# A change to a kernel

A Trainium2 kernel in Tile for eight cores. Each change is traced through the code before it is run; then its result is given, and at the end why.

## The reference

~~~python
import numpy as np
import jax
import jax.numpy as jnp
def _softmax(x, axis=-1):
    return jax.nn.softmax(x, axis=axis)
def _gelu(x):
    return jax.nn.gelu(x, approximate=True)
def _silu(x):
    return jax.nn.silu(x)
def _sigmoid(x):
    return jax.nn.sigmoid(x)
def _layernorm(x, axis=-1, eps=1e-05):
    m = jnp.mean(x, axis=axis, keepdims=True)
    v = jnp.var(x, axis=axis, keepdims=True)
    return (x - m) / jnp.sqrt(v + eps)
def _scatter_add(tgt, idx, src, axis=0):
    return tgt.at[idx].add(src)
def _segment_sum(src, seg, n):
    return jax.ops.segment_sum(src, seg, n)
kernel_name = 'mk_prb_d1_jaxref_r4_e54384'
def setup_float32(seed: int=0):
    np.random.seed(seed)
    _w = jnp.asarray
    def _L0_attn_setup():
        import jax, jax.numpy as jnp
        import numpy as np
        NUM_HEADS = 16
        ROPE_BASE = 10000.0
        def _rotate_half(x):
            xr = x.reshape(*x.shape[:-1], -1, 2)
            x1, x2 = (xr[..., 0], xr[..., 1])
            return jnp.stack((-x2, x1), axis=-1).reshape(x.shape)
        def _rope(x):
            hd = x.shape[-1]
            n = x.shape[-2]
            inv_freq = 1.0 / ROPE_BASE ** (jnp.arange(0, hd, 2, dtype=jnp.float32) / hd)
            freqs = jnp.outer(jnp.arange(n, dtype=jnp.float32), inv_freq)
            freqs = jnp.repeat(freqs, 2, axis=-1)
            return x * jnp.cos(freqs) + _rotate_half(x) * jnp.sin(freqs)
        key = jax.random.key(0)
        k0, k1, k2 = jax.random.split(key, 3)
        B, N, D = (2, 512, 256)
        X = jax.random.normal(k0, (B, N, D), jnp.float32)
        Wqkv = jax.random.normal(k1, (D, 3 * D), jnp.float32) * D ** (-0.5)
        Wout = jax.random.normal(k2, (D, D), jnp.float32) * D ** (-0.5)
        bout = jnp.zeros((D,), jnp.float32)
        return {'X': X, 'Wqkv': Wqkv, 'Wout': Wout, 'bout': bout}
    _L0_attn_in = _L0_attn_setup()
    def _L0_ffn_setup():
        import jax, jax.numpy as jnp
        import numpy as np
        NUM_TRUE = 8
        NUM_NULL = 2
        NUM_EXPERTS = NUM_TRUE + NUM_NULL
        TOP_K = 2
        key = jax.random.key(0)
        k0, k1, k2 = jax.random.split(key, 3)
        B, S, D = (4, 512, 256)
        inputs = jax.random.normal(k0, (B, S, D), dtype=jnp.float32)
        gate_w = jax.random.normal(k1, (NUM_EXPERTS, D), dtype=jnp.float32) * 0.02
        gate_b = jnp.zeros((NUM_EXPERTS,), dtype=jnp.float32)
        expert_w = jax.random.normal(k2, (NUM_TRUE, D, D), dtype=jnp.float32) * 0.02
        expert_b = jnp.zeros((NUM_TRUE, D), dtype=jnp.float32)
        return {'inputs': inputs, 'gate_w': gate_w, 'gate_b': gate_b, 'expert_w': expert_w, 'expert_b': expert_b}
    _L0_ffn_in = _L0_ffn_setup()
    _d = {'L0_attn_X': _L0_attn_in['X'], 'L0_attn_Wqkv': _L0_attn_in['Wqkv'], 'L0_attn_Wout': _L0_attn_in['Wout'], 'L0_attn_bout': _L0_attn_in['bout'], 'L0_ffn_gate_w': _L0_ffn_in['gate_w'], 'L0_ffn_gate_b': _L0_ffn_in['gate_b'], 'L0_ffn_expert_w': _L0_ffn_in['expert_w'], 'L0_ffn_expert_b': _L0_ffn_in['expert_b']}
    _x0 = _d['L0_attn_X']
    _d['L0_attn_X'] = jax.random.normal(jax.random.fold_in(jax.random.key(0), 1), (2, 2048, 256), dtype=_x0.dtype)
    del _x0
    return _d
def reference_float32(L0_attn_X, L0_attn_Wqkv, L0_attn_Wout, L0_attn_bout, L0_ffn_gate_w, L0_ffn_gate_b, L0_ffn_expert_w, L0_ffn_expert_b):
    def _L0_attn_ref(X, Wqkv, Wout, bout):
        import jax, jax.numpy as jnp
        import numpy as np
        NUM_HEADS = 16
        ROPE_BASE = 10000.0
        def _rotate_half(x):
            xr = x.reshape(*x.shape[:-1], -1, 2)
            x1, x2 = (xr[..., 0], xr[..., 1])
            return jnp.stack((-x2, x1), axis=-1).reshape(x.shape)
        def _rope(x):
            hd = x.shape[-1]
            n = x.shape[-2]
            inv_freq = 1.0 / ROPE_BASE ** (jnp.arange(0, hd, 2, dtype=jnp.float32) / hd)
            freqs = jnp.outer(jnp.arange(n, dtype=jnp.float32), inv_freq)
            freqs = jnp.repeat(freqs, 2, axis=-1)
            return x * jnp.cos(freqs) + _rotate_half(x) * jnp.sin(freqs)
        B, N, D = X.shape
        H = NUM_HEADS
        hd = D // H
        scale = hd ** (-0.5)
        qkv = X @ Wqkv
        q, k, v = jnp.split(qkv, 3, axis=-1)
        def to_heads(t):
            return t.reshape(B, N, H, hd).transpose(0, 2, 1, 3)
        Q, K, V = (to_heads(q), to_heads(k), to_heads(v))
        Q = _rope(Q)
        K = _rope(K)
        scores = jnp.einsum('bhnd,bhmd->bhnm', Q, K) * scale
        causal = jnp.tril(jnp.ones((N, N), dtype=bool))
        scores = jnp.where(causal, scores, -jnp.inf)
        attn = jax.nn.softmax(scores, axis=-1)
        out = jnp.einsum('bhnm,bhmd->bhnd', attn, V)
        out = out.transpose(0, 2, 1, 3).reshape(B, N, D)
        return out @ Wout + bout
    def _L0_ffn_ref(inputs, gate_w, gate_b, expert_w, expert_b):
        import jax, jax.numpy as jnp
        import numpy as np
        NUM_TRUE = 8
        NUM_NULL = 2
        NUM_EXPERTS = NUM_TRUE + NUM_NULL
        TOP_K = 2
        D = inputs.shape[-1]
        x = inputs.reshape(-1, D)
        gate_logits = x @ gate_w.T + gate_b
        gate_probs = jax.nn.softmax(gate_logits, axis=-1)
        weights, selected = jax.lax.top_k(gate_probs, TOP_K)
        true_mask = selected < NUM_TRUE
        true_weights = weights * true_mask
        denom = true_weights.sum(axis=-1, keepdims=True)
        denom = jnp.where(denom > 0, denom, jnp.ones_like(denom))
        norm_w = (true_weights / denom).astype(x.dtype)
        one_hot = jax.nn.one_hot(selected, NUM_EXPERTS, dtype=norm_w.dtype)
        combine_w = jnp.einsum('tk,tke->te', norm_w, one_hot)[:, :NUM_TRUE]
        expert_out = jnp.einsum('td,edh->teh', x, expert_w) + expert_b[None, :, :]
        out = jnp.einsum('te,teh->th', combine_w, expert_out)
        return out.reshape(inputs.shape[:-1] + (out.shape[-1],))
    x = L0_attn_X
    xn = _layernorm(x, axis=-1)
    x = x + _L0_attn_ref(xn, L0_attn_Wqkv, L0_attn_Wout, L0_attn_bout) + _L0_ffn_ref(xn, L0_ffn_gate_w, L0_ffn_gate_b, L0_ffn_expert_w, L0_ffn_expert_b)
    return x
_drawn_inputs = setup_float32
def setup_float32(seed=0):
    import zlib
    import numpy as np
    out = dict(_drawn_inputs(seed))
    spreads = {'L0_attn_bout': (0.0, 0.1), 'L0_ffn_gate_b': (0.0, 0.1), 'L0_ffn_expert_b': (0.0, 0.1)}
    factors = {}
    for name, (base, spread) in spreads.items():
        noise = np.random.default_rng([zlib.crc32(name.encode()), seed]).standard_normal(out[name].shape)
        drawn = base * np.exp(spread * noise) if base else spread * noise
        out[name] = jnp.asarray(drawn.astype(out[name].dtype))
    for name, factor in factors.items():
        out[name] = (out[name] * factor).astype(out[name].dtype)
    return out
def setup_inputs():
    return {k: jnp.asarray(v).astype(jnp.bfloat16) for k, v in setup_float32(0).items()}
def reference(**inputs):
    out = reference_float32(**{k: v.astype(jnp.float32) for k, v in inputs.items()})
    return jax.tree.map(lambda v: v.astype(jnp.bfloat16), out)
~~~

## The kernel

This version passes the check below. Parts that the changes do not touch are left out, as marked.

~~~python
import contextlib
import numpy as np
import ml_dtypes
import concourse.bass as bass
import concourse.tile as tile
from concourse import mybir
F32 = mybir.dt.float32
BF16 = mybir.dt.bfloat16
ALU = mybir.AluOpType
ACTF = mybir.ActivationFunctionType
AX = mybir.AxisListType
N = 2048
D = 256
GROUPS = [list(range(8))]
PIECES = [(0, 512), (512, 512), (1024, 512), (1536, 384), (1920, 128)]
HEAT = 1150
BIG = float(np.float32(3.0e38).astype(ml_dtypes.bfloat16))
LIMIT = (4.0 * 60.0) ** 2
SUBS = [(0, 0, 256), (0, 256, 256), (1, 512, 512), (2, 1024, 512), (3, 1536, 384), (4, 1920, 128)]
def input_shard_spec():
    return {"L0_attn_X": ("core_a", None, None)}
def _tables():
# ... lines 23 to 26 left out
    rope = np.tile(half, (4, 1)).astype(ml_dtypes.bfloat16)
# ... lines 28 to 38 left out
def _plan():
    lanes = []
    for h in range(4):
        lane = [[]]
        full = room = 384
        for si, (pi, q0, qw) in enumerate(SUBS):
            for kb in range((q0 + qw) // 128):
                a = max(q0, 128 * kb)
                while a < q0 + qw:
                    w = min(room, q0 + qw - a)
                    lane[-1].append((pi, h, kb, a, w, full - room))
# ... lines 50 to 54 left out
            if si < 2:
                full = room = (448, 512)[si]
        if not lane[-1]:
            lane.pop()
        lanes.append(lane)
    banks = [lanes[h][r] for r in range(len(lanes[0])) for h in range(4)]
    width = [b[-1][5] + b[-1][4] for b in banks]
    groups, i, odd = [], 0, 0
    while i < len(banks):
        n = 1
        while n < 3 - odd and i + n < len(banks) and width[i + n] == width[i]:
            n += 1
        groups.append((banks[i:i + n], width[i]))
# ... lines 68 to 70 left out
def kernel(tc: tile.TileContext, ins: dict, outs: list) -> None:
    nc = tc.nc
    ET = mybir.EngineType
# ... lines 74 to 85 left out
    scratch = nc.dram_tensor("c_scratch", [8, 512], BF16)
    st = contextlib.ExitStack()
    with st:
        const = st.enter_context(tc.tile_pool(name="const", bufs=1))
        work = st.enter_context(tc.tile_pool(name="work", bufs=2))
        ppool = st.enter_context(tc.tile_pool(name="ppool", bufs=5))
# ... lines 92 to 95 left out
        X = const.tile([128, 16, 256], BF16, name="X")
        xv = x_d[0, :, :].rearrange("(n p) d -> p n d", p=128)
        cst = const.tile([128, 650], BF16, name="cst")
        rope = const.tile([128, N], BF16, name="rope")
        wfull = const.tile([128, 2, 3, 4, 64], BF16, name="wfull")
        warm = const.tile([128, 1], F32, name="warm")
        wsrc = const.tile([128, 512], BF16, name="wsrc")
        VA = const.tile([128, 16, 4, 32], BF16, name="VA")
        woutp = const.tile([128, 4, 256], BF16, name="woutp")
        xo = const.tile([128, 4, 256], BF16, name="xo")
        gw = const.tile([10, 256], BF16, name="gw")
        gb = const.tile([128, 10], BF16, name="gb")
        ebias = const.tile([9, 256], BF16, name="ebias")
        ew = const.tile([128, 8, 2, 256], BF16, name="ew")
# ... lines 110 to 117 left out
        nc.scalar.activation(out=warm[:], in_=warm[:], func=ACTF.Exp)
        ga = nc.scalar.partition_id() % 4
        nc.sync.dma_start(out=cst[:, 256:650], in_=const_dd[:, 256:650])
        nc.sync.dma_start(out=rope[:, 512:1024], in_=rope_dd[:, 512:1024])
        nc.gpsimd.memset(VA[:], 1.0)
        gpool = nc.gpsimd.partition_id() % 4
        nc.vector.memset(woutp[:], 0.0)
        bdve = nc.vector.partition_id() // 4
        osend = [const.tile([128, 2, 512], BF16, name="osend%d" % c) for c in range(3)]
        for c in range(3):
            nc.vector.memset(osend[c][:], 0.0)
        gs = nc.sync.partition_id() % 4
        nc.sync.dma_start(out=xo[:], in_=x_d[0, :, :].rearrange("(c g p) d -> p c g d", g=4, p=128)[:, :, bass.ds(gs, 1), :].squeeze(2))
        nc.sync.dma_start(out=X[:, 8:12, :], in_=xv[:, 8:12, :])
        nc.sync.dma_start(out=gw[:], in_=gw_d[:, :])
# ... lines 133 to 139 left out
        for h in range(4):
            nc.sync.dma_start(out=woutp[32 * h:32 * h + 16, :, :], in_=wo_v[h])
        ident = cst[:, 0:128]
        fold = cst[:, 128:256]
# ... lines 144 to 148 left out
        wps = ps_o.tile([128, 512], F32, name="OT")
        def dummy(n):
            for _ in range(n):
                nc.tensor.matmul(wps[:], lhsT=wsrc[:, 0:128], rhs=wsrc[:], start=True, stop=True)
        dummy(14)
        wqk = const.tile([128, 2, 8, 2, 8, 2], BF16, name="wqk")
        wv = const.tile([128, 2, 64], BF16, name="wv")
        def wslice(s, g):
            return wfull[:, :, s, bass.ds(g, 1), :].squeeze(2)
        def wprep_act(s, g):
            r = wslice(s, g)
            nc.scalar.copy(out=wqk[:, :, 4 * s:4 * s + 4, 0].rearrange("p k h i t -> p k h (i t)"), in_=r.rearrange("p k (h i) -> p k h i", h=4))
            rt = r.rearrange("p k (h i t) -> p k h i t", h=4, t=2)
            nc.scalar.mul(out=wqk[:, :, 4 * s:4 * s + 4, 1, :, 0], in_=rt[:, :, :, :, 1], mul=-1.0)
            nc.scalar.copy(out=wqk[:, :, 4 * s:4 * s + 4, 1, :, 1], in_=rt[:, :, :, :, 0])
        wqk_f = wqk[:].rearrange("p k a b c d -> p k (a b c d)")
        XT = const.tile([128, 2, N], BF16, name="XT")
        QK = const.tile([128, 2, N], BF16, name="QK")
        KT = const.tile([128, N], BF16, name="KT")
        QT = QK[:, 0, :]
        stats = const.tile([128, 16, 6], F32, name="stats")
        mv = const.tile([128, 16, 2], F32, name="mv")
        rstd = const.tile([128, 16], F32, name="rstd")
        nmr = const.tile([128, 16], F32, name="nmr")
        ve = const.tile([128, 16], F32, name="ve")
        mhalf = const.tile([128, 4], F32, name="mhalf")
        nc.vector.memset(mhalf[:], -0.5)
        def rows(i):
            return X[:, i, :]
        def ln_stats(i0, n):
            for i in range(i0, i0 + n):
                nc.vector.bn_stats(out=stats[:, i, :], in_=rows(i))
            for i in range(i0, i0 + n):
                nc.vector.bn_aggr(out=mv[:, i, :], in_=stats[:, i, :])
        def ln_rstd(i0, n):
            nc.vector.tensor_scalar(out=ve[:, i0:i0 + n], in0=mv[:, i0:i0 + n, 1], scalar1=1e-5, scalar2=None, op0=ALU.add)
            nc.gpsimd.tensor_tensor(out=rstd[:, i0:i0 + n], in0=ve[:, i0:i0 + n], in1=mhalf[:, 0:n], op=ALU.pow)
        def ln_dve(i, dst):
            nc.vector.tensor_scalar(out=dst, in0=rows(i), scalar1=mv[:, i, 0:1], scalar2=rstd[:, i:i + 1], op0=ALU.subtract, op1=ALU.mult)
        def ln_pool(i0, n, dst):
            nc.gpsimd.tensor_tensor(out=nmr[:, i0:i0 + n], in0=mv[:, i0:i0 + n, 0], in1=rstd[:, i0:i0 + n], op=ALU.mult)
            nc.gpsimd.tensor_scalar(out=nmr[:, i0:i0 + n], in0=nmr[:, i0:i0 + n], scalar1=-1.0, scalar2=None, op0=ALU.mult)
            for i in range(i0, i0 + n):
                nc.gpsimd.tensor_scalar(out=dst[:, i - i0, :], in0=rows(i), scalar1=rstd[:, i:i + 1], scalar2=nmr[:, i:i + 1], op0=ALU.mult, op1=ALU.add)
        def transposes(src, n):
            tp = ps_m.tile([128, 2, 128 * n], BF16, name="misc")
            for j in range(n):
                for k in range(2):
                    nc.tensor.transpose(tp[:, k, 128 * j:128 * j + 128], src[:, j, 128 * k:128 * k + 128], ident)
            return tp
        def proj(dst, s, t0, tw):
            for k in range(2):
                nc.tensor.matmul(dst, lhsT=wqk_f[:, k, 128 * s:128 * s + 128], rhs=XT[:, k, t0:t0 + tw], start=(k == 0), stop=(k == 1))
        def vproj(n0, n):
            vp = ps_m.tile([128, n, 64], F32, name="misc")
            for j in range(n):
                for k in range(2):
                    nc.tensor.matmul(vp[:, j, :], lhsT=XT[:, k, 128 * (n0 + j):128 * (n0 + j) + 128], rhs=wv[:, k, :], start=(k == 0), stop=(k == 1))
            return vp
        def vcopy(vp, n0, n):
            nc.vector.tensor_copy(out=VA[:, n0:n0 + n, :, 0:16], in_=vp[:].rearrange("p j (h i) -> p j h i", h=4))
        def ropemul(s, ps, t0, tw):
            nc.vector.tensor_tensor(out=QK[:, s, t0:t0 + tw], in0=ps, in1=rope[:, t0:t0 + tw], op=ALU.mult)
        stats_done = [0]
        def stats_gen(n0, xn):
            ln_stats(n0, 2)
            yield 0.95, 0, 1
            ln_stats(n0 + 2, 2)
            ln_rstd(n0, 4)
            ln_pool(n0 + 2, 2, xn[:, 2:4, :])
            stats_done[0] += 1
            yield 1.0, 0, 2
            for j in range(2):
                ln_dve(n0 + j, xn[:, j, :])
            yield 0.5, 0, 1
        def chunk_gen(t0, xn):
            n0, tw = t0 // 128, 512
            for hf in range(2):
                tp = transposes(xn[:, 2 * hf:2 * hf + 2, :], 2)
                nc.vector.tensor_copy(out=XT[:, :, t0 + 256 * hf:t0 + 256 * hf + 256], in_=tp[:])
                yield 0.35, 0.25, 1
            pk = ps_m.tile([128, tw], F32, name="misc")
            proj(pk[:], 1, t0, tw)
            ropemul(1, pk[:], t0, tw)
            yield 0.6, 0.5, 1
            pf = ps_m.tile([128, tw], F32, name="misc")
            nc.tensor.matmul(pf[:], lhsT=fold, rhs=QK[:, 1, t0:t0 + tw], start=True, stop=True)
            nc.vector.tensor_copy(out=KT[:, t0:t0 + tw], in_=pf[:])
            yield 0.6, 0.25, 1
            pq = ps_m.tile([128, tw], F32, name="misc")
            proj(pq[:], 0, t0, tw)
            ropemul(0, pq[:], t0, tw)
            yield 0.6, 0.5, 1
            vp = vproj(n0, 4)
            vcopy(vp, n0, 4)
            yield 0.35, 0.3, 1
        every = {pi: const.tile([128, 8, PIECES[pi][1]], BF16, name="every%d" % pi) for pi in (3, 4)}
        orecv = [const.tile([128, 8, 128], BF16, name="orecv%d" % c) for c in range(3)]
        y_all = [const.tile([128, 8, 256], BF16, name="y_all%d" % c) for c in range(3)]
        f_last = const.tile([128, 8, 256], BF16, name="f_last")
        f_mine = const.tile([128, 4, 256], BF16, name="f_mine")
        turn = [0]
        def next_stream():
            turn[0] += 1
            return "s%d" % (turn[0] % 3)
        def gather(dst, src):
            with tc.collective(replica_groups=GROUPS, shared_outs=[dst], sems=1, stream=next_stream()) as cc:
                (recv,) = cc.sems
                cc.remote_dma_broadcast_einops(dst, src, remote_sem=recv, repeat="R p f -> S p R f")
                cc.wait_inc(recv, 16, acquire=[dst])
        def exchange(dst, src):
            with tc.collective(replica_groups=GROUPS, shared_outs=[dst], sems=1, stream=next_stream()) as cc:
                (recv,) = cc.sems
                cc.remote_dma_broadcast_einops(dst, src, remote_sem=recv, rearrange="R p S f -> S p R f")
                cc.wait_inc(recv, 16, acquire=[dst])
        def finish_gen(pi, osb):
            q0, qw = PIECES[pi]
            nt = qw // 128
            lt = ps_m.tile([128, nt, 4], F32, name="misc")
            for j in range(nt):
                nc.tensor.matmul(lt[:, j, :], lhsT=osb[:, 128 * j:128 * j + 128], rhs=sel, start=True, stop=True)
            rl = work.tile([128, 4, 4, 1], F32, name="rl")
            nc.vector.reciprocal(out=rl[:, 0:nt, :, 0], in_=lt[:])
            rx = work.tile([128, 4, 4, 32], BF16, name="rx")
            nc.vector.tensor_copy(out=rx[:, 0:nt], in_=rl[:, 0:nt].to_broadcast([128, nt, 4, 32]))
            yield 0.6, 0.2, 1
            rb = ps_m.tile([128, 512], F32, name="misc")
            for j in range(nt):
                nc.tensor.matmul(rb[:, 128 * j:128 * j + 128], lhsT=rx[:, j].rearrange("p h i -> p (h i)"), rhs=ident, start=True, stop=True)
            if pi < 3:
                nc.vector.tensor_tensor(out=osend[pi][:, bass.ds(bdve, 1), :].squeeze(1), in0=osb[:], in1=rb[:], op=ALU.mult)
                exchange(orecv[pi][:], osend[pi][:].rearrange("p b (g f) -> p (b g) f", g=4))
            else:
                otn = work.tile([128, 512], BF16, name="otn")
                nc.vector.tensor_tensor(out=otn[:, 0:qw], in0=osb[:, 0:qw], in1=rb[:, 0:qw], op=ALU.mult)
                gather(every[pi][:], otn[:, 0:qw])
            yield 0.6, 0.2, 1
        def own_gen(c):
            while not f_done[0]:
                yield 0, 0, 1
            w = ps_m.tile([128, 256], F32, name="misc")
            for r in range(8):
                nc.tensor.matmul(w[:], lhsT=orecv[c][:, r, :], rhs=woutp[:, r % 4, :], start=(r == 0), stop=(r == 7))
            y = work.tile([128, 256], BF16, name="y_own")
            nc.vector.tensor_tensor(out=y[:], in0=w[:], in1=f_mine[:, c, :], op=ALU.add)
            gather(y_all[c][:], y[:])
            for b in range(2):
                nc.sync.dma_start(out=out_d[b, 512 * c:512 * c + 512, :].rearrange("(g p) d -> p g d", p=128), in_=y_all[c][:, 4 * b:4 * b + 4, :])
            yield 0.35, 0.9, 1
        def out_tile(pi, j, y, w):
            q0, qw = PIECES[pi]
            jc = (q0 + 128 * j) // 128 % 4
            for b in range(2):
                for gg in range(4):
                    nc.tensor.matmul(w[:, b, :], lhsT=every[pi][:, 4 * b + gg, 128 * j:128 * j + 128], rhs=woutp[:, gg, :], start=(gg == 0), stop=(gg == 3))
            nc.vector.tensor_tensor(out=y[:, j], in0=w, in1=f_last[:, jc:jc + 5:4, :], op=ALU.add)
            nc.sync.dma_start(out=out_d[:, q0 + 128 * j:q0 + 128 * j + 128, :].rearrange("b p d -> p b d"), in_=y[:, j])
        def out_gen(pi):
            nt = PIECES[pi][1] // 128
            y = work.tile([128, nt, 2, 256], BF16, name="y%d" % nt)
            for j in range(nt):
                w = ps_m.tile([128, 2, 256], F32, name="misc")
                out_tile(pi, j, y, w[:])
                yield 0.6, 0.9, 1
        def ffn_gen():
            while stats_done[0] < 2:
                yield 0, 0, 1
            mvo = const.tile([128, 4, 2], F32, name="mvo")
            rso = const.tile([128, 4], F32, name="rso")
            nc.gpsimd.tensor_copy(out=mvo[:], in_=mv[:].rearrange("p (c g) s -> p c g s", g=4)[:, :, bass.ds(gpool, 1), :].squeeze(2))
            nc.gpsimd.tensor_copy(out=rso[:], in_=rstd[:].rearrange("p (c g) -> p c g", g=4)[:, :, bass.ds(gpool, 1)].squeeze(2))
            xnT = const.tile([128, 2, 512], BF16, name="xnT")
            xrT = const.tile([128, 2, 512], BF16, name="xrT")
# ... lines 322 to 324 left out
            gp = ps_m.tile([128, 2, 10], BF16, name="misc")
            for k in range(2):
                nc.tensor.transpose(gp[:, k, :], gw[:, 128 * k:128 * k + 128], ident[0:10, 0:10])
            gwT = const.tile([128, 2, 10], BF16, name="gwT")
            nc.vector.tensor_copy(out=gwT[:], in_=gp[:])
            yield 0.1, 0.1, 1
            lp = ps_m.tile([128, 5, 10], F32, name="misc")
# ... lines 332 to 336 left out
            lraw = const.tile([128, 5, 10], F32, name="lraw")
            nc.vector.tensor_copy(out=lraw[:], in_=lp[:])
            lg = const.tile([128, 4, 10], F32, name="lg")
            lm = const.tile([128, 4, 10], F32, name="lm")
            top = const.tile([128, 4, 8], F32, name="top")
            rep = const.tile([128, 4, 10], F32, name="rep")
# ... lines 343 to 345 left out
            pool.tensor_tensor(out=lm[:], in0=lm[:], in1=rso[:].unsqueeze(2).to_broadcast([128, 4, 10]), op=ALU.mult)
            pool.tensor_tensor(out=lg[:], in0=lm[:], in1=gb[:].unsqueeze(1).to_broadcast([128, 4, 10]), op=ALU.add)
            yield 0.1, 0.0, 2
            for j in range(4):
                nc.vector.max(out=top[:, j, :], in_=lg[:, j, :])
            pe = const.tile([128, 4, 10], F32, name="pe")
            pool.tensor_tensor(out=pe[:], in0=lg[:], in1=top[:, :, 0:1].to_broadcast([128, 4, 10]), op=ALU.subtract)
# ... lines 353 to 360 left out
            den = const.tile([128, 4, 1], F32, name="den")
            dz = const.tile([128, 4, 1], F32, name="dz")
            nc.vector.reduce_sum(out=den[:], in_=pe[:, :, 0:8], axis=AX.X)
            nc.vector.scalar_tensor_tensor(out=dz[:], in0=den[:], scalar=0.0, in1=den[:], op0=ALU.is_equal, op1=ALU.add)
            nc.vector.reciprocal(out=dz[:], in_=dz[:])
            cw = const.tile([128, 4, 8], BF16, name="cw")
            pool.tensor_tensor(out=cw[:], in0=pe[:, :, 0:8], in1=dz[:].to_broadcast([128, 4, 8]), op=ALU.mult)
            cT = const.tile([9, 512], BF16, name="cT")
            pool.memset(cT[:], 1.0)
            yield 0.5, 0, 2
            while not done_chunks[0]:
                yield 0, 0, 1
            for k in range(2):
                nc.sync.dma_start(out=xnT[:, k, :].rearrange("p (c t) -> p c t", c=4), in_=XT[:, k, :].rearrange("p (c g t) -> p c g t", c=4, g=4)[:, :, bass.ds(gs, 1), :].squeeze(2))
            cp = ps_m.tile([8, 512], BF16, name="misc")
            for j in range(4):
                nc.tensor.transpose(cp[:, 128 * j:128 * j + 128], cw[:, j, :], ident)
            nc.vector.tensor_copy(out=cT[0:8, :], in_=cp[:])
            nc.sync.dma_start(out=scratch[:, :], in_=cT[0:8, :])
            cb = const.tile([128, 8, 512], BF16, name="cb")
            for e in range(0, 8, 4):
                nc.sync.dma_start(out=cb[:, e:e + 4], in_=scratch[e:e + 4, :].partition_broadcast(128))
            yield 0.35, 0.3, 4
            xs = const.tile([128, 8, 2, 512], BF16, name="xs")
            def scale(j, e0, eng):
                t = slice(128 * j, 128 * j + 128)
                eng.tensor_tensor(out=xs[:, e0:e0 + 4, :, t], in0=xnT[:, :, t].unsqueeze(1).to_broadcast([128, 4, 2, 128]), in1=cb[:, e0:e0 + 4, t].unsqueeze(2).to_broadcast([128, 4, 2, 128]), op=ALU.mult)
            scale(2, 4, pool)
            scale(3, 4, pool)
            scale(0, 0, nc.vector)
            yield 0.6, 0, 1
            for j in range(4):
                fp = ps_m.tile([128, 256], F32, name="misc")
                nc.tensor.matmul(fp[:], lhsT=cT[:, 128 * j:128 * j + 128], rhs=ebias[:], start=True, stop=False)
                for e in range(8):
                    for k in range(2):
                        nc.tensor.matmul(fp[:], lhsT=xs[:, e, k, 128 * j:128 * j + 128], rhs=ew[:, e, k, :], start=False, stop=(e == 7 and k == 1))
                    if e == 1 and j < 2:
                        scale(j, 4, nc.vector)
                    if e == 5 and j < 3:
                        scale(j + 1, 0, nc.vector)
                    yield 0.6 * (e == 1 and j < 2 or e == 5 and j < 3), 0.27, 0
                nc.vector.tensor_tensor(out=f_mine[:, j, :], in0=fp[:], in1=xo[:, j, :], op=ALU.add)
                yield 0.35, 0.0, 1
            gather(f_last[:], f_mine[:, 3, :])
            f_done[0] = True
            yield 0, 0, 1
        flag = const.tile([1, 1], mybir.dt.int32, name="flag")
        bound = const.tile([128, 4, 2], F32, name="bound")
        def guard_gen():
            for c in range(4):
                while c > 1 and chunks_done[0] < c - 1:
                    yield 0, 0, 1
                sq = work.tile([128, 2, 512], BF16, name="sq")
                for t, v in ((0, QK[:, 0, 512 * c:512 * c + 512]), (1, KT[:, 512 * c:512 * c + 512])):
                    nc.vector.tensor_tensor(out=sq[:, t], in0=v, in1=v, op=ALU.mult)
                    yield 0.37, 0, 1
                np_ = ps_m.tile([128, 4, 2, 4], F32, name="misc")
                for j in range(4):
                    for t in range(2):
                        nc.tensor.matmul(np_[:, j, t, :], lhsT=sq[:, t, 128 * j:128 * j + 128], rhs=own, start=True, stop=True)
                nc.vector.reduce_max(out=bound[:, c, :], in_=np_[:].rearrange("p j t h -> p t j h"), axis=AX.XY)
                yield 0.2, 0.25, 1
            bm = const.tile([128, 2], BF16, name="bm")
            nc.vector.reduce_max(out=bm[:], in_=bound[:].rearrange("p c t -> p t c"), axis=AX.X)
            bp = ps_m.tile([1, 2, 128], F32, name="misc")
            for t in range(2):
                nc.tensor.matmul(bp[:, t, :], lhsT=bm[:, t:t + 1], rhs=ident, start=True, stop=True)
            b2 = const.tile([1, 2], F32, name="b2")
            nc.vector.reduce_max(out=b2[:], in_=bp[:], axis=AX.X)
            nc.vector.tensor_scalar(out=flag[:], in0=b2[:, 0:1], scalar1=b2[:, 1:2], scalar2=LIMIT, op0=ALU.mult, op1=ALU.is_gt)
            guard_done[0] = True
            yield 0.5, 0.1, 2
        def true_max_path(g, osbs):
            one = ps_m.tile([128, 512], F32, name="misc")
            lowhot = const.tile([128, 2], F32, name="lowhot")
            nc.vector.tensor_copy(out=lowhot[:], in_=cst[:, 648:650])
            for t0 in range(0, N, 512):
                p = one
                nc.tensor.matmul(p[:], lhsT=fold16, rhs=QT[:, t0:t0 + 512], start=True, stop=True)
                nc.vector.tensor_copy(out=QT[:, t0:t0 + 512], in_=p[:])
                v = KT[:, t0:t0 + 512]
                nc.vector.tensor_scalar(out=v, in0=v, scalar1=lowhot[:, 0:1], scalar2=lowhot[:, 1:2], op0=ALU.mult, op1=ALU.add)
            rowmask = const.tile([128, 3968], BF16, name="rowmask")
            colmask = const.tile([128, 2432], BF16, name="colmask")
            tq = one[:, 0:128]
            nc.tensor.matmul(tq, lhsT=tri, rhs=ident, start=True, stop=True)
            nc.vector.memset(rowmask[:, 0:1920], 0.0)
            nc.vector.tensor_scalar(out=rowmask[:, 1920:2048], in0=tq, scalar1=-BIG, scalar2=None, op0=ALU.add)
            nc.vector.memset(rowmask[:, 2048:3968], -BIG)
            nc.vector.memset(colmask[:, 0:384], -BIG)
            nc.vector.tensor_scalar(out=colmask[:, 384:512], in0=tri, scalar1=-BIG, scalar2=None, op0=ALU.add)
            nc.vector.memset(colmask[:, 512:2432], 0.0)
            mrow = const.tile([128, 4, 32], BF16, name="mrow")
            nc.vector.memset(mrow[:], 0.0)
            sm = const.tile([128, 512], F32, name="sm")
            mx = const.tile([128, 4, 4], F32, name="mx")
            m = const.tile([128, 4], F32, name="m")
            ptmp = const.tile([128, 512], BF16, name="ptmp")
            qi = const.tile([128, 128], BF16, name="qi")
            ki = const.tile([128, 128], BF16, name="ki")
            vi = const.tile([128, 4, 32], BF16, name="vi")
            with tc.For_i(0, 16) as i:
                nc.vector.tensor_copy(out=qi[:], in_=QT[:, bass.ds(i * 128, 128)])
                for h in range(4):
                    r = slice(32 * h, 32 * h + 32)
                    for c in range(4):
                        p = one
                        nc.tensor.matmul(p[:], lhsT=qi[r, :], rhs=KT[r, 512 * c:512 * c + 512], start=True, stop=True)
                        nc.vector.tensor_tensor(out=sm[:], in0=p[:], in1=rowmask[:, bass.ds(1920 + 512 * c - i * 128, 512)], op=ALU.add)
                        nc.vector.reduce_max(out=mx[:, h, c:c + 1], in_=sm[:], axis=AX.X)
                nc.vector.reduce_max(out=m[:], in_=mx[:], axis=AX.X)
                nc.vector.tensor_scalar(out=mrow[:, :, 16], in0=m[:], scalar1=-1.0, scalar2=None, op0=ALU.mult)
                p = one[:, 0:128]
                nc.tensor.matmul(p, lhsT=mrow[:].rearrange("p h i -> p (h i)"), rhs=ident, start=True, stop=True)
                v = QT[:, bass.ds(i * 128, 128)]
                nc.vector.tensor_tensor(out=v, in0=v, in1=p, op=ALU.add)
            OT = ps_o.tile([128, 512], F32, name="OT")
            for pi in osbs:
                q0 = PIECES[pi][0]
                nc.tensor.matmul(OT[:], lhsT=wsrc[:, 0:128], rhs=wsrc[:], start=True, stop=False, skip_group_check=True)
                with tc.For_i(0, q0 // 128 + 4) as kb:
                    nc.vector.tensor_copy(out=ki[:], in_=KT[:, bass.ds(kb * 128, 128)])
                    nc.vector.tensor_copy(out=vi[:], in_=VA[:, bass.ds(kb, 1), :, :].squeeze(1))
                    for h in range(4):
                        r = slice(32 * h, 32 * h + 32)
                        p = one
                        nc.tensor.matmul(p[:], lhsT=ki[r, :], rhs=QT[r, q0:q0 + 512], start=True, stop=True)
                        nc.vector.tensor_tensor(out=sm[:], in0=p[:], in1=colmask[:, bass.ds(384 + q0 - kb * 128, 512)], op=ALU.add)
                        nc.scalar.activation(out=ptmp[:], in_=sm[:], func=ACTF.Exp, scale=0.25)
# ... lines 491 to 493 left out
            def scores(dst, bank):
                for (pi, h, kb, a, w, off) in bank:
                    nc.tensor.matmul(dst[:, off:off + w], lhsT=KT[32 * h:32 * h + 32, 128 * kb:128 * kb + 128], rhs=QT[32 * h:32 * h + 32, a:a + w], start=True, stop=True)
# ... lines 497 to 525 left out
        def fill(g):
            banks, width = groups[g]
            S = ps_s.tile([128, 3 - g % 2, 512], F32, name="S%d" % (g % 2))
            for si in range(max(len(b) for b in banks)):
                for bi, bank in enumerate(banks):
                    if si >= len(bank):
                        continue
                    (pi, h, kb, a, w, off) = bank[si]
                    nc.tensor.matmul(S[:, bi, off:off + w], lhsT=KT[32 * h:32 * h + 32, 128 * kb:128 * kb + 128], rhs=QT[32 * h:32 * h + 32, a:a + w], start=True, stop=True)
            S_t[g] = S
        def expo(g):
            banks, width = groups[g]
            P = ppool.tile([128, 3 - g % 2, 512], BF16, name="P%d" % (g % 2))
            nb = len(banks)
            nc.scalar.activation(out=P[:, 0:nb, 0:width], in_=S_t.pop(g)[:, 0:nb, 0:width], func=ACTF.Exp, scale=0.25)
            P_t[g] = P
        def mask(g):
            banks, width = groups[g]
            P = P_t[g]
            diag = [[off for (pi, h, kb, a, w, off) in bank if a == 128 * kb] for bank in banks]
            bi, nb, cost = 0, len(banks), 0.0
            while bi < nb:
                e = bi + 1
                while e < nb and diag[e] == diag[bi]:
                    e += 1
                for o in diag[bi]:
                    v = P[:, bi:e, o:o + 128]
                    nc.vector.tensor_tensor(out=v, in0=v, in1=tri.unsqueeze(1).to_broadcast([128, e - bi, 128]), op=ALU.min)
                    cost += 0.06 + 0.07 * (e - bi)
                bi = e
            return cost
        cur = {"pi": 0, "OT": None, "pos": 0}
        def pv(g):
            lanes = [[], [], [], []]
            while cur["pos"] < len(units):
                pi, gi, si, bi, u = units[cur["pos"]]
                if row_end[si_row(u)] > g or pi != cur["pi"]:
                    break
                lanes[u[1]].append(units[cur["pos"]])
                cur["pos"] += 1
            batch = [lane[i] for i in range(max(map(len, lanes))) for lane in lanes if i < len(lane)]
            for pi, gi, si, bi, u in batch:
                if cur["OT"] is None:
                    cur["OT"] = ps_o.tile([128, 512], F32, name="OT")
                (_, h, kb, a, w, off) = u
                c0 = a - PIECES[pi][0]
                seen = done.get((pi, h), 0)
                nc.tensor.matmul(cur["OT"][32 * h:32 * h + 32, c0:c0 + w], lhsT=VA[:, kb, h, :], rhs=P_t[gi][:, bi, off:off + w], start=(seen == 0), stop=(seen + 1 == total[pi, h]), tile_position=(0, 32 * h), skip_group_check=True)
                done[pi, h] = seen + 1
                left[pi] -= 1
            pi = cur["pi"]
            if pi < len(PIECES) and left[pi] == 0:
                qw = PIECES[pi][1]
                osb = work.tile([128, 512], BF16, name="osb", bufs=3)
                nc.vector.tensor_copy(out=osb[:, 0:qw], in_=cur["OT"][:, 0:qw])
                cur["pi"] += 1
                cur["OT"] = None
                return pi, osb
            return None
# ... lines 585 to 587 left out
        xnA, xnB, xnC, xnD = [work.tile([128, 2, 256], BF16, name="xn" + c) for c in "ABCD"]
        def norm2(i0, xn):
            for j in range(2):
                ln_dve(i0 + j, xn[:, j, :])
        def xt_act(xn, t0):
            tp = transposes(xn, 2)
            nc.scalar.copy(out=XT[:, :, t0:t0 + 256], in_=tp[:])
        ln_stats(0, 2)
        ln_rstd(0, 2)
        ln_stats(2, 2)
        ln_rstd(2, 2)
        norm2(0, xnA)
        xt_act(xnA, 0)
        norm2(2, xnB)
        xt_act(xnB, 256)
        SA = ps_s.tile([128, 3, 512], F32, name="S0")
        SQ = ps_s.tile([128, 2, 512], F32, name="S1")
        proj(SA[:, 0, 0:256], 1, 0, 256)
        proj(SQ[:, 0, 0:256], 0, 0, 256)
        ln_stats(4, 2)
        ln_rstd(4, 2)
        ropemul(1, SA[:, 0, 0:256], 0, 256)
        ropemul(0, SQ[:, 0, 0:256], 0, 256)
        dummy(2)
        nc.tensor.matmul(SA[:, 1, 0:256], lhsT=fold, rhs=QK[:, 1, 0:256], start=True, stop=True)
        nc.scalar.copy(out=KT[:, 0:256], in_=SA[:, 1, 0:256])
        KB = ps_m.tile([128, 256], F32, name="misc")
# ... lines 615 to 621 left out
        FB = ps_m.tile([128, 256], F32, name="misc")
        nc.tensor.matmul(FB[:], lhsT=fold, rhs=QK[:, 1, 256:512], start=True, stop=True)
        nc.scalar.copy(out=KT[:, 256:512], in_=FB[:])
        fill(1)
        expo(1)
        xt_act(xnC, 512)
        ln_stats(6, 2)
        ln_rstd(6, 2)
        dummy(2)
        fill(2)
        def kq(t0):
            for s_ in (1, 0):
                p = ps_m.tile([128, 256], F32, name="misc")
                proj(p[:], s_, t0, 256)
                ropemul(s_, p[:], t0, 256)
        def fold_act(t0):
            p = ps_m.tile([128, 256], F32, name="misc")
            nc.tensor.matmul(p[:], lhsT=fold, rhs=QK[:, 1, t0:t0 + 256], start=True, stop=True)
            nc.scalar.copy(out=KT[:, t0:t0 + 256], in_=p[:])
        kq(512)
        norm2(6, xnD)
        expo(2)
        dummy(1)
        fold_act(512)
        xt_act(xnD, 768)
        fill(3)
        expo(3)
        dummy(1)
# ... lines 650 to 652 left out
        fold_act(768)
        mask(1)
        fill(4)
        vcopy(vproj(4, 4), 4, 4)
        mask(2)
        active = []
        done_chunks, f_done = [False], [False]
        def add(gen, slot, wait=0):
            active.append([gen, slot + wait])
        def zip_gen(a, b):
            for r in a:
                yield r
                yield next(b)
            yield from b
        xn2 = work.tile([128, 4, 256], BF16, name="xn2")
        xn3 = work.tile([128, 4, 256], BF16, name="xn3")
        def seq(a, b):
            yield from a
            yield 0, 0, 1
            yield from b
        c2 = seq(stats_gen(8, xn2), chunk_gen(1024, xn2))
        c3 = chunk_gen(1536, xn3)
        ffn = ffn_gen()
        need = {2: c2, 3: c3}
        add(c2, 4)
        add(stats_gen(12, xn3), 6)
        add(c3, 12)
        guard = guard_gen()
        chunks_done, guard_done, chunk_set = [0], [False], set()
        add(guard, 14)
        add(ffn, 10)
        def finished(gen):
            if gen in (c2, c3):
                chunk_set.add(2 if gen is c2 else 3)
                chunks_done[0] = len(chunk_set)
                done_chunks[0] = len(chunk_set) == 2
        def force(gen):
            for _ in gen:
                pass
            active[:] = [a for a in active if a[0] is not gen]
            finished(gen)
        def heat(n):
            w = PIECES[cur["pi"]][1]
            while n > 0:
                m = min(n, w)
                nc.tensor.matmul(cur["OT"][:, 0:m], lhsT=wsrc[:, 0:128], rhs=wsrc[:, 0:m], start=False, stop=False, skip_group_check=True)
                n -= m
        cols_of = [sum(u[4] for bank in banks for u in bank) / 4 for banks, w in groups]
        window = [0.0, 0.0]
        G = len(groups)
        pending, checked = {}, False
        dve = pe_t = last_slot = 0.0
        held = False
        for g in range(4, G + 1):
            if not checked and cur["OT"] is None and guard_done[0]:
                checked = True
                unsafe = nc.values_load(flag[:], min_val=0, max_val=1)
                with tc.If(unsafe > 0):
                    true_max_path(g, pending)
                for pi in pending:
                    add(finish_gen(pi, pending[pi]), g + 1 + pi)
                    add(own_gen(pi), g + 8 + pi)
            if g + 1 < G:
                for c in {u[3] // 512 for bank in groups[g + 1][0] for u in bank}:
                    if c in need:
                        force(need.pop(c))
                fill(g + 1)
            if g < G:
                expo(g)
            slot = 0.05 + 0.427 * (len(groups[g][0]) if g < G else 1)
            dve = max(0.0, dve - last_slot) + mask(g - 1)
            pe_t = max(0.0, pe_t - last_slot) + 0.3
            last_slot = slot
            f = None
            before = cur["pos"]
            if g >= G - 4 or g % 2 == 0 or held:
                before = cur["pos"]
                f = pv(g - 2 if g < G - 1 else g - 1)
                pe_t += (0.11 + 0.045 * (cur["pos"] - before)) if cur["pos"] > before else 0.0
                held = f is not None
            if f is not None:
                if not checked:
                    pending[f[0]] = f[1]
                elif f[0] < 3:
                    add(finish_gen(*f), g + 4)
                    add(own_gen(f[0]), g + 12)
                else:
                    active.insert(0, [finish_gen(*f), g + 1])
                dve += 0.6
            cols = sum(t[4][4] for t in units[before:cur["pos"]]) / 4 + (cols_of[g + 1] if g + 1 < G else 0)
            switched = False
            for item in list(active):
                while item[1] <= g and dve < slot + 0.2 and pe_t < slot + 0.15:
                    try:
                        d, p, wait = next(item[0])
                        dve += d
                        cols += 1900 * p
                        pe_t += p + 0.11 * (p > 0 and not switched)
                        switched = switched or p > 0
                        item[1] = g + wait
                    except StopIteration:
                        active.remove(item)
                        finished(item[0])
                        break
            lack = 3 * HEAT - sum(window) - cols
            if lack > 64 and g < G - 1 and cur["OT"] is not None and all(done.get((cur["pi"], h), 0) for h in range(4)):
                n = min(1024, int(lack / 64) * 64)
                heat(n)
                cols += n
            window = [window[1], cols]
        while active:
            force(active[0][0])
        while cur["pi"] < len(PIECES):
            f = pv(G)
            force(finish_gen(*f))
        for pi in (3, 4):
            force(out_gen(pi))
~~~

## The check

Each version is built for the chip and then run in the instruction-level simulator with its race detector on. The run must end, and the outputs must be finite and agree with the reference within bounds. A version can fail by a data race, a semaphore race, a deadlock, NaN or inf, wrong values, a read of memory that it has not written, or a refusal by the build. The simulator fills memory that was never written with NaN and refuses most reads of bytes that still belong to an earlier tile. Tile gives a tile its slot at its first write; tiles of one tag take their slots in the order in which the code first writes them, while other ready work may be reordered; a deadlock over slots is found when the kernel is built. The race detector takes semaphore waits and drains, with what follows from them, as order. Queue order serves between TensorE's matmuls and transposes, except in the row-tile case below; on another engine it does not order a compute instruction's write after an earlier compute instruction's read, whatever the distance. It also counts as data races, when nothing orders them, two engines on one PSUM bank and 32-partition quadrant, reads included; two matmuls from different row tiles of one tiling mode into one bank and quadrant; and two Pool instructions in which different Q7 cores both read or both write the same 16 partitions, the cores being counted from each operand's start partition. A wait on an engine's compute instruction covers its earlier compute instructions. Most reads of SBUF or PSUM bytes last written under another tensor's name are refused, padding included.

## Change 1, to the kernel above

~~~diff
--- before.py
+++ after.py
@@ -380,7 +380,7 @@
             cb = const.tile([128, 8, 512], BF16, name="cb")
             for e in range(0, 8, 4):
                 nc.sync.dma_start(out=cb[:, e:e + 4], in_=scratch[e:e + 4, :].partition_broadcast(128))
-            yield 0.35, 0.3, 4
+            yield 0.35, 0.3, 7
             xs = const.tile([128, 8, 2, 512], BF16, name="xs")
             def scale(j, e0, eng):
                 t = slice(128 * j, 128 * j + 128)
@@ -627,6 +627,7 @@
         xt_act(xnC, 512)
         ln_stats(6, 2)
         ln_rstd(6, 2)
+        ln_stats(8, 2)
         dummy(2)
         fill(2)
         def kq(t0):
@@ -640,6 +641,11 @@
             nc.scalar.copy(out=KT[:, t0:t0 + 256], in_=p[:])
         kq(512)
         norm2(6, xnD)
+        ln_stats(10, 2)
+        ln_rstd(8, 4)
+        xn2 = work.tile([128, 4, 256], BF16, name="xn2")
+        ln_pool(8, 4, xn2)
+        stats_done[0] += 1
         expo(2)
         dummy(1)
         fold_act(512)
@@ -664,23 +670,18 @@
                 yield r
                 yield next(b)
             yield from b
-        xn2 = work.tile([128, 4, 256], BF16, name="xn2")
         xn3 = work.tile([128, 4, 256], BF16, name="xn3")
-        def seq(a, b):
-            yield from a
-            yield 0, 0, 1
-            yield from b
-        c2 = seq(stats_gen(8, xn2), chunk_gen(1024, xn2))
+        c2 = chunk_gen(1024, xn2)
         c3 = chunk_gen(1536, xn3)
         ffn = ffn_gen()
         need = {2: c2, 3: c3}
         add(c2, 4)
         add(stats_gen(12, xn3), 6)
-        add(c3, 12)
+        add(c3, 11)
         guard = guard_gen()
         chunks_done, guard_done, chunk_set = [0], [False], set()
         add(guard, 14)
-        add(ffn, 10)
+        add(ffn, 8)
         def finished(gen):
             if gen in (c2, c3):
                 chunk_set.add(2 if gen is c2 else 3)
~~~

### Trace

1. The hunks in order.
 - `yield 0.35, 0.3, 4` becomes `7` in `ffn_gen`, after the `cb` loads: host-side slot count only.
 - `ln_stats(8, 2)` is added after `ln_rstd(6, 2)`: reads X[:, 8:10], writes `stats` and `mv` columns 8-9.
 - After `norm2(6, xnD)`: `ln_stats(10, 2)`, `ln_rstd(8, 4)`, tile `xn2` (work, [128,4,256] BF16), `ln_pool(8, 4, xn2)`, and `stats_done[0] += 1`.
 - The later `xn2` line, `seq` and the generator `stats_gen(8, xn2)` go; `c2` is a bare `chunk_gen(1024, xn2)` at slot 4.
 - `add(c3, 12)` becomes 11, `add(ffn, 10)` becomes 8.

2. Are the inputs of the new prelude statistics written? `nc.sync.dma_start(out=X[:, 8:12, :], in_=xv[:, 8:12, :])` is issued far above, and Tile makes the VectorE reader wait for it. The call sites are legal: `mhalf[:, 0:n]` with n=4 is its full width, and `ve`, `rstd` and `nmr` take columns 8-11, which no other call uses. Closed.

3. Is `ln_pool(8, 4, xn2)` sound? `dst[:, i - i0, :]` gives rows 0-3 of `xn2` for i = 8..11, so all four rows are written, where formerly rows 0-1 came from `ln_dve`. Every operand is SBUF and starts at partition 0, so each Q7 core stays on its own 16 partitions; the Trainium skill's GPSIMD page limits the stale-read hazard between cores to partitions that a different core wrote. `x*rstd - mean*rstd` equals `(x-mean)*rstd` up to rounding. Closed by the loop `for i in range(i0, i0 + n)`.

4. Does removing `stats_gen(8, xn2)` lose a count or a wait? Its `stats_done[0] += 1` is replaced in the prelude, so `while stats_done[0] < 2` in `ffn_gen` still opens once `stats_gen(12, xn3)` has run its `ln_rstd`. `seq` has no other printed user. `finished` still compares with the new `c2`. Closed.

5. Does `c3` at 11 still follow the writes of `xn3`? `stats_gen(12, xn3)` writes rows 2-3 by `ln_pool` in its second step, which ends `yield 1.0, 0, 2`; rows 0-1 are written by `ln_dve` only in its third step. `chunk_gen` starts with `transposes(xn[:, 2 * hf:2 * hf + 2, :], 2)` at hf=0, that is rows 0-1. Nothing but slot numbers ties the two generators, so the budget loop has to be run.

6. The groups. Part of `_plan` is left out; the printed fields fix the lane rows as widths 384, 448, 448, then 512. With `n < 3 - odd` and a break where width changes, and with the alternation that `3 - g % 2` requires: g0 row0 h0-2; g1 row0 h3; g2 row1 h0-2; g3 row1 h3 + row2 h0; g4 row2 h1-3; g5 row3 h0-1; g6 row3 h2-3 + row4 h0; g7 row4 h1-2; g8 row4 h3 + row5 h0-1; g9 row5 h2-3; g10 row6 h0-2. From g4 to g11, the slot is 1.331 on even g and 0.904 on odd g. The limits are slot+0.2 for `dve` and slot+0.15 for `pe_t`: 1.531/1.481 even, 1.104/1.054 odd. `units` is partly hidden; the count below takes it in row order with `row_end` the last group of a row.

7. The active list is c2, stats, c3, guard, ffn.
 - g4: dve = mask(3) = 0.26; pe = 0.3 + pv of row0 (8 units, 0.47) = 0.77. c2's first step gives dve 0.61, pe 1.13.
 - g5: dve = mask(4) = 0.54; pe 0.3. c2's second step: 0.89, 0.66.
 - g6: dve 0; pv of rows 1-2 (20 units, 1.01) gives pe 1.31 and ends piece 0, dve 0.6. c2's `pk` step: dve 1.2, pe 1.92. Stats is due at 6, but 1.92 is not below 1.481: blocked.
 - g7: dve 0; pe 0.589 + 0.3 = 0.889; `held` calls pv, which has no ready row. c2's `pf`: pe 1.249, not below 1.054: stats blocked.
 - g8: pe 0.345 + 0.3 + 0.29 (row3, 4 units) = 0.935. c2's `pq`: pe 1.545, not below 1.481: stats blocked, ffn too.
 - g9: pe 0.214 + 0.3 = 0.514. c2's `vp`: dve 0.35, pe 0.924. Stats passes both limits and runs its first step: dve 1.3, next slot 10. ffn is blocked by dve.
 - g10: dve 0.396; pe 0.02 + 0.3 + 0.29 = 0.61. c2 ends. Stats runs its second step: `xn3` rows 2-3 written, dve 1.396, `item[1]` = 10 + 2 = 12. c3 waits for 11. ffn may take a step, whose cost is partly hidden.

8. What happens at g11? Stats carries 12, so `item[1] <= g` is false and it is skipped. c3 carries 11. Without ffn's step, dve is 1.396 - 1.331 = 0.065 with mask(10) = 0, and pe is 0.3; the limits are 1.104 and 1.054. ffn would need to add more than a full microsecond of either to stop c3, while its printed early yields are around 0.1. So c3's first step runs: the transposes read `xn3[:, 0, :]` and `xn3[:, 1, :]`, whose only writer, `ln_dve(n0 + j, xn[:, j, :])`, is not traced until g12.

9. Could Tile repair that order? It derives dependencies from the order of the code: the write at g12 becomes a write after the read. No missing slot stops the build; the read simply finds bytes that nothing wrote. With the former number 12, stats at 12 would stand ahead of c3 in the list, and a budget that blocks stats blocks c3 as well in that trip; 11 removes that protection.

10. How sensitive is this to the hidden lines? Stats escapes only if its second step runs by g9, hence its first by g8. It is kept out at g6, g7 and g8 by c2's back-to-back TensorE steps, with margins 0.44, 0.195 and 0.064. The last is the narrowest and rests on four units of row3 at 0.045 each.

11. Remaining places. c2 reads `xn2`, all written in the prelude. `ffn` at 8 is held by `stats_done`, and at `done_chunks` it waits for c2 and c3. The 4 to 7 change only delays the `xs` work. `own_gen` still sits behind `ffn` in the final `force` loop, so that loop ends. No fault there.

12. Weighing: one fault is found, in the traced program order and so on every schedule: at g11 TensorE reads the first two rows of `xn3` before any write. The simulator should stop at a read of never-written SBUF, ahead of any NaN reaching an output. The forecast is an uninitialised read.

Verdict before the run: it reads memory that it has not written, or goes out of bounds (chance of passing: 9 in 100).

### Result

The version produced NaN or inf.

~~~text
concourse.bass_interp.WorkerFailure: Worker process crashed during simulation: 1 (exit code 1), 2 (exit code 1), 3 (exit code 1), 4 (exit code 1), 5 (exit code 1), 6 (exit code 1), 7 (exit code 1), 8 (exit code 1)
Worker 1 raised bass_rust.NonfiniteError: misc_558 has 65536 nan elements, 100%
(The other workers' errors are in this exception's `raised`, and on stderr.)
~~~

## Trying a fix

Step 8 found this fault: `misc_558`, 65536 elements and 100% NaN, matches the [128, 2, 256] tile of `c3`'s first `transposes`, fed wholly by the two unwritten rows of `xn3`. `add(c3, 11)` set it off; chaining the generators orders them for every budget, as 12 alone would not.

~~~diff
--- before.py
+++ after.py
@@ -673,10 +673,12 @@
         xn3 = work.tile([128, 4, 256], BF16, name="xn3")
         c2 = chunk_gen(1024, xn2)
-        c3 = chunk_gen(1536, xn3)
+        def seq(a, b):
+            yield from a
+            yield from b
+        c3 = seq(stats_gen(12, xn3), chunk_gen(1536, xn3))
         ffn = ffn_gen()
         need = {2: c2, 3: c3}
         add(c2, 4)
-        add(stats_gen(12, xn3), 6)
-        add(c3, 11)
+        add(c3, 6)
         guard = guard_gen()
         chunks_done, guard_done, chunk_set = [0], [False], set()
~~~

`c3` now exhausts `stats_gen(12, xn3)` before its first transpose, also under `force`, so all four rows are written first. `finished` still recognises `c3`, and `stats_done` still reaches 2. No tile is added. The chunk may finish a few slots later, which moves `guard` and `ffn`; an interleaving of `misc` tiles or another fault hidden by the NaN is the remaining risk, and columns from 1536 are needed only much later. Chance of passing: 80 in 100.

The patched version passed the check.

The run confirms that putting `stats_gen(12, xn3)` ahead of `chunk_gen(1536, xn3)` removes the NaN; it was not repeated on a chip. The patch cures the fault, in `force` too. It gives up the separate start at 11: by the trace's count the statistics end at g12 and the chunk starts at g13 at the earliest. The other hunks of change 1 stay. The forecast's "needed only much later" rests on left-out lines of `_plan`.

## Why change 1 failed

The deciding rule is Tile's: it takes dependencies in code order, so a write traced later is ordered after the read and cannot feed it. Before the change, slot numbers and list order alone, 6 and 12 with the statistics listed first, protected these rows.

On a chip there is harm as well: the transposes would consume leftover bytes, so K, Q and V of two row tiles would be wrong (not run).

The trace in hindsight. The verdict before the run named the right fault but the wrong class of result. Steps 5 to 9 decided the fault, and the patched version, which changes only the order of these two generators, bears them out.

Step 12 is false in "The simulator should stop at a read of never-written SBUF": the read went through, and the run stopped on NaN in a PSUM tile.

Steps 6, 7, 8 and 10 rest partly on left-out lines: `units`, `row_end`, the toggle of `odd`, and ffn's early costs. The result fits them, but the message prints no slot number, so the exact trip stays likely.

To carry over. When a change moves slot numbers of host-side generators that share a tile, step both through the budget loop and check that every row is written in code order before the consumer first reads that row. Chain the two generators, or gate the consumer by a count that follows the last write; with such a gate, a `force` of the consumer never ends unless the producer has been run first.
